# A change to a kernel

A Trainium2 kernel in raw Bass. Each change is traced through the code before it is run; then its result is given, and at the end why.

## The inputs

The reference program's inputs, by name, type and shape:

~~~text
x: float32 [8, 256, 128]
ctx_1024: float32 [8, 512, 128]
mask_1x1xSxS2_ff0: float32 [1, 1, 256, 512]
L0_xattn_Wq: float32 [128, 128]
L0_xattn_Wk: float32 [128, 128]
L0_xattn_Wv: float32 [128, 128]
L0_xattn_Wo: float32 [128, 128]
L0_ffn_gate_w: float32 [16, 128]
L0_ffn_bias_e: float32 [16]
L0_ffn_up_w: float32 [16, 64, 128]
L0_ffn_down_w: float32 [16, 128, 64]
L0_ffn_shared_up: float32 [256, 128]
L0_ffn_shared_down: float32 [128, 256]
L1_xattn_W: float32 [128, 256]
L1_xattn_b: float32 [128]
L1_ffn_w_router: float32 [128, 8]
L1_ffn_w_up: float32 [7, 128, 512]
L1_ffn_w_gate: float32 [7, 128, 512]
L1_ffn_w_down: float32 [7, 512, 128]
L1_ffn_ws_up: float32 [128, 512]
L1_ffn_ws_gate: float32 [128, 512]
L1_ffn_ws_down: float32 [512, 128]
L2_xattn_Wq: float32 [128, 128]
L2_xattn_bq: float32 [128]
L2_xattn_Aq: float32 [16, 128]
L2_xattn_Bq: float32 [128, 16]
L2_xattn_Wf: float32 [256, 128]
L2_xattn_bf: float32 [256]
L2_xattn_Af: float32 [16, 128]
L2_xattn_Bf: float32 [256, 16]
L2_xattn_Wp: float32 [128, 128]
L2_xattn_bp: float32 [128]
L2_xattn_Ap: float32 [16, 128]
L2_xattn_Bp: float32 [128, 16]
L2_ffn_gate: float32 [128, 8]
L2_ffn_experts_w1: float32 [8, 128, 512]
L2_ffn_experts_w2: float32 [8, 512, 128]
L2_ffn_experts_w3: float32 [8, 128, 512]
L3_xattn_Wq: float32 [128, 128]
L3_xattn_bq: float32 [128]
L3_xattn_Wk: float32 [128, 128]
L3_xattn_bk: float32 [128]
L3_xattn_Wv: float32 [128, 128]
L3_xattn_bv: float32 [128]
L3_xattn_Wo: float32 [128, 128]
L3_xattn_bo: float32 [128]
L3_ffn_expert_sel: float32 [64, 128]
L3_ffn_keys: float32 [64, 128, 128]
L3_ffn_values: float32 [64, 128, 128]
~~~

## The kernel

This version passes the check below. Parts that the changes do not touch are left out, as marked.

~~~python
from contextlib import ExitStack
import numpy as np
import concourse.bass as bass
from concourse import mybir
F32 = mybir.dt.float32
BF16 = mybir.dt.bfloat16
F16 = mybir.dt.float16
I32 = mybir.dt.int32
U32 = mybir.dt.uint32
ACT = mybir.ActivationFunctionType
ALU = mybir.AluOpType
AX = mybir.AxisListType
ds = bass.ds
P = 128
B = 8
# ... lines 16 to 24 left out
PARTS = 3
# ... lines 26 to 30 left out
E_GATED = 8
# ... lines 32 to 35 left out
REGION = N
TABLE3 = E3 * REGION + E3 * P
ZEROS = 2048
ZERO_PIECES = 17
ROUTED_SCALE = 2.5
L0_AT = E_GATED * GATED_COLS
ZERO_AT = L0_AT + 2 * 10 * P + 16
IOTA_AT, TRI_AT, PART_AT, BEFORE_AT, FIELD_AT, CONSTS = 0, 64, 192, 193, 209, 213
class Count:
    def __init__(self, eng, sem, base=0):
        self.eng, self.sem, self.base, self.n = eng, sem, base, 0
# ... lines 47 to 49 left out
    def wait(self):
        self.eng.wait_ge(self.sem, self.base + self.n)
# ... lines 52 to 54 left out
class Core:
    def __init__(self, nc, ctx):
# ... lines 57 to 70 left out
        self.rstd = self.sb("rstd", [P, NT], F32)
        self.shift = self.sb("shift", [P, NT], F32)
        self.ctx_sum = self.sb("ctx_sum", [P, B], F32)
        self.const = self.sb("const", [P, CONSTS], F32)
        self.w0_in, self.w1_in, self.w2_in, self.w3_in = (self.sem(f"w{n}_in") for n in range(4))
        self.rows_zero = self.sem("rows_zero")
# ... lines 77 to 84 stand in the diff
        at = slice(tile, tile + 1) if isinstance(tile, int) else ds(tile, 1)
        return self.nc.vector.bn_stats(self.stats[:, at, :].rearrange("p o s -> p (o s)"), self.x[:, at, :].rearrange("p o d -> p (o d)"))
    def sb(self, name, shape, dt):
        return self.ctx.enter_context(self.nc.sbuf_tensor(name, shape, dt))
    def sem(self, name):
        return self.ctx.enter_context(self.nc.semaphore(name))
class Phase:
# ... lines 92 to 95 left out
    def sb(self, name, shape, dt):
        return self.buffers.enter_context(self.c.nc.sbuf_tensor(self.tag + name, shape, dt))
    def sem(self, name):
        s = self.signals.enter_context(self.c.nc.semaphore(self.tag + name))
        self.sems.append(s)
        return s
# ... lines 102 to 104 left out
def zero_used(c, sp):
    numbers = sorted(s.num for phase in c.used for s in phase.sems)
    while numbers:
        first = last = numbers.pop(0)
        while numbers and numbers[0] == last + 1:
            last = numbers.pop(0)
        sp.sem_clear(range(first, last + 1))
# ... lines 112 to 115 left out
def need(eng, sem, n):
    if not isinstance(n, int) or n > 0:
        eng.wait_ge(sem, n)
def norm_phase(c, n):
# ... lines 120 to 122 left out
    by = {0: ("by_dve", 3), 1: ("by_dve", 3), 2: ("by_dve", 3), 3: ("by_act", 1)}
    def tiles_of(name):
        return [t for t in range(NT) if by[t % 4][0] == name]
    with nc.Block() as block:
# ... lines 127 to 144 left out
        def _(act):
# ... lines 146 to 148 left out
            for t in tiles_of("by_act"):
                nc.scalar.activation(c.xn[:, t, :], c.x[:, TPB + t, :], ACT.Identity, bias=c.shift[:, t:t + 1],
# ... lines 151 to 163 left out
def background(c, layer, arg, sp, i):
    if layer == 0:
        cols, rows = L0_AT // 8, TABLE // 8
        sp.dma_start(c.wa[:, ds(cols * i, cols)], arg["f1_w"][:, ds(cols * i, cols)]).then_inc(c.w1_in, 16)
        zeros = c.wa[:, ZERO_AT:ZERO_AT + 1024].unsqueeze(1).to_broadcast([P, rows // 1024, 1024])
        sp.dma_start(c.rows_in[ds(rows * i, rows), :].rearrange("(p n r) d -> p n (r d)", p=P, r=8), zeros).then_inc(c.rows_zero, 16)
# ... lines 170 to 176 stand in the diff
def attention_phase(c, layer, arg):
    nc = c.nc
    causal = layer == 2
    keys = 2 * P if causal else CTX
    kt_n = keys // P
    NA = NB = 1 if causal else 2
    SPAN = 384 if causal else 1024
    scale = float(D) ** -0.5
    tag = f"a{layer}_"
    with Phase(c, tag) as ph:
        sb, sem = ph.sb, ph.sem
# ... lines 188 to 204 left out
        k_dram = nc.dram_tensor(tag + "k_dram", [2, SLOTS, P, keys], BF16)
        q_dram = nc.dram_tensor(tag + "q_dram", [2, SLOTS, P, TOK], BF16)
# ... lines 207 to 210 left out
            E = sb("E", [P, EBUFS, SPAN], F32)
# ... lines 212 to 237 left out
        loaded, mask_in = sem("loaded"), sem("mask_in")
# ... lines 239 to 244 left out
        full_k, full_q, full_v = sem("full_k"), sem("full_q"), sem("full_v")
# ... lines 246 to 257 left out
        def reach(eng, s, n):
            if n > 0:
                eng.wait_ge(s, n)
# ... lines 261 to 265 left out
        def q_slots(b, first, n):
            return q_dram[b % 2, first:first + n].rearrange("s r k -> r s k"), q_part[:, 0:n, :]
# ... lines 268 to 275 left out
        with nc.Block() as block:
            @block.sync
            def _(sp):
                def load_ctx(b):
                    sp.dma_start(ctxT[:, b % 2, :], arg["ctxT"][:, b, 0:keys]).then_inc(ctx_in[b % 2], 16)
                def k_out(b):
                    reach(sp, parts_k, b + 1)
                    for first, n, part in ((0, 3, 0), (3, 2, 1), (5, 1, 2)):
                        sp.dma_start(k_dram[b % 2, first:first + n].rearrange("s r k -> r s k"),
                                     k_part[:, part:part + 1, :].to_broadcast([P, n, keys])).then_inc(out_k, 16)
                def q_out(b):
                    reach(sp, parts_q, b + 1)
                    for first, n in ((0, 3), (3, 2), (5, 1)):
                        sp.dma_start(*q_slots(b, first, n)).then_inc(out_q, 16)
                def parts_out(b, first=False):
                    for g in range(2):
                        reach(sp, stack[b % 2][g], 64 * (b // 2))
                    if first:
# ... lines 294 to 313 left out
                if causal:
                    load_ctx(0)
                    sp.dma_start(w[:, :, :], arg["a2_w"]).then_inc(loaded, 16)
                    sp.dma_start(lora_a[:, :, :], arg["a2_lora_a"]).then_inc(loaded, 16)
                    sp.dma_start(lora_b[:, :, :], arg["a2_lora_b"]).then_inc(loaded, 16)
                    sp.dma_start(bias_qk[:, :], arg["a2_bias_qk"]).then_inc(loaded, 16)
                    sp.dma_start(bias_row[:, :, :], arg["a2_bias_row"]).then_inc(loaded, 16)
                    sp.dma_start(bias_v[:, :], arg["a2_bias_v"]).then_inc(loaded, 16)
                    load_ctx(1)
                else:
                    xs = arg["x"].rearrange("b (t p) d -> p (b t) d", p=P)
                    sp.dma_start(c.x[:, TPB:TPB + 4, :], xs[:, 0:4, :]).then_inc(x_in[0], 16)
                    sp.dma_start(w[:, :, :], arg["a0_w"]).then_inc(loaded, 16)
# ... lines 327 to 338 left out
                parts_out(1, first=True)
# ... lines 340 to 346 left out
                for i in range(B):
# ... lines 348 to 360 left out
                    background(c, layer, arg, sp, i)
# ... lines 362 to 463 left out
            def _(dve):
# ... lines 465 to 472 left out
                def normalise_x(tiles, n):
                    first, last = tiles[0], tiles[-1] + 1
# ... lines 475 to 477 left out
                    rstd = c.rstd[:, first:last]
                    nc.vector.tensor_scalar(rstd, c.mean_var[:, first:last, 1], EPS, None, ALU.add).then_inc(var, 1)
                    dve.wait_ge(std, n + 1)
                    nc.vector.reciprocal(rstd, c.std[:, first:last]).then_inc(var, 1)
# ... lines 482 to 583 left out
            def _(act):
# ... lines 585 to 594 left out
                def keep_k(b):
# ... lines 596 to 598 left out
                    bias = bias_qk[:, 1:2] if causal else 0.0
                    nc.scalar.activation(k_part[:, 0, :], misc[:, 0:keys], ACT.Identity, bias=bias)
                    nc.scalar.activation(k_full[:, :], misc[:, 0:keys], ACT.Identity, bias=bias).then_inc(full_k, 1)
                def keep_q(b, bank=misc):
# ... lines 603 to 605 left out
                    bias = bias_q[:, :] if causal else 0.0
                    nc.scalar.activation(q_part[:, 0, :], bank[:, 0:TOK], ACT.Identity, bias=bias, scale=scale)
                    nc.scalar.activation(q_full[:, :], bank[:, 0:TOK], ACT.Identity, bias=bias, scale=scale).then_inc(full_q, 1)
                def keep_v(b, bank=misc):
                    reach(act, proj_v, b + 1)
                    reach(act, pv_done, GROUPS * (b - 1))
                    nc.scalar.copy(V[:, b % 2, :, :, 0:D], bank[:, 0:keys].rearrange("k (t h d) -> k t h d", t=kt_n, h=H)).then_inc(full_v, 1)
# ... lines 613 to 633 left out
                if causal:
                    act.wait_ge(loaded, LOADS)
                    nc.scalar.mul(bias_q[:, :], bias_qk[:, 0:1], scale).then_inc(bias_scaled, 1)
                    nc.scalar.activation(bias_vv[:, :], c.ident[:, :], ACT.Identity, bias=bias_v[:, :], scale=0.0).then_inc(bias_scaled, 1)
# ... lines 638 to 644 left out
                for first, n in ((0, 3), (3, 2), (5, 1)):
                    nc.scalar.dma_start(*q_slots(0, first, n)).then_inc(out_q, 16)
# ... lines 647 to 685 left out
            def _(pe):
# ... lines 687 to 736 left out
                def weigh_v(b, g, k):
                    G = GROUPS * b + g
                    n = H * b + 4 * g + 4
                    if k == 0:
                        reach(pe, cut_done if causal else exp_done, n if causal else NB * n)
                        reach(pe, full_v, b + 1)
                        reach(pe, norm_done, G - 1)
                    for m in range(4):
                        h = 4 * g + m
                        first = P * k if causal else 0
                        at = 2 * P * k if causal else TOK * k
                        last = nc.tensor.matmul(o_bank[G % 2][32 * m:32 * m + PVC, first:TOK], V[:, b % 2, k, h, :],
                                                E[:, h % EBUFS, at:at + TOK - first], start=(k == 0), stop=(k == kt_n - 1))
# ... lines 750 to 791 left out
                def program(masked):
# ... lines 793 to 810 left out
                    reach(pe, full_v, 1)
                    heads_together(masked, 0, 0, 0, H - LAG)
                    for i in range(B):
                        for h in range(1, H + 1):
# ... lines 815 to 840 left out
                            if h == 9 and i > 0:
                                reach(pe, full_v, min(i + 2, B))
# ... lines 843 to 846 left out
                            if h == LAG + 9 and i + 1 < B:
                                reach(pe, full_v, i + 2)
# ... lines 849 to 860 left out
                pe.wait_ge(loaded, LOADS)
# ... lines 862 to 892 left out
                        program(True)
                    with pe.Else():
                        program(False)
        release_used(c)
CHUNK = 512
NC = N // CHUNK
# ... lines 899 to 909 stand in the diff
    order = list(range(weighted, tiles)) + list(range(weighted))
    RB = 3 if gate else 12
    r = ph.sb("relu", [P, RB, CHUNK], F32)
    prod = ph.sb("prod", [P, 2, CHUNK], F32)
    hT = hidden[:, 0:2 * tiles * CHUNK].rearrange("p (b i t) -> p b i t", b=2, i=tiles)
    up_bank, side_bank, down_bank = c.bank[0:2], c.bank[2:4], c.bank[4:6]
    sides = tiles if gate else weighted
    up_done, side_done, act_done, prod_done, h_done = (ph.sem(n) for n in ("up_done", "side_done", "act_done", "prod_done", "h_done"))
    down_done, x_done = ph.sem("down_done"), ph.sem("x_done")
# ... lines 919 to 926 left out
    with nc.Block() as block:
        @block.sync
        def _(sp):
            router.loads(sp)
        @block.tensor
        def _(pe):
            def up_product(q, k):
                n, i = tiles * q + k, order[k]
                need(pe, act_done if not gate else prod_done, n - 1)
                rhs = c.xnT[:, CHUNK * (first + q):CHUNK * (first + q + 1)]
                nc.tensor.matmul(up_bank[n % 2][:, :], up[i], rhs, start=True, stop=True).then_inc(up_done, 1)
            def side_product(q, k):
# ... lines 939 to 941 left out
                rhs = c.xnT[:, CHUNK * (first + q):CHUNK * (first + q + 1)]
# ... lines 943 to 945 left out
                else:
                    lhsT, rows = router.scale_rows(i, q)
# ... lines 948 to 956 left out
            router.pe(pe)
            for q in range(chunks):
                if q == 0 and not gate:
                    for k in range(tiles):
                        up_product(q, k)
                    router.pe_weights(pe)
# ... lines 963 to 970 left out
        def _(act):
            router.act(act)
            for q in range(chunks):
                for k in range(tiles):
                    n = tiles * q + k
                    if gate:
                        act.wait_ge(side_done, n + 1)
                        need(act, h_done, n + 1 - RB)
                        nc.scalar.activation(r[:, n % RB, :], side_bank[n % 2][:, :], ACT.Silu).then_inc(act_done, 1)
                    else:
# ... lines 981 to 987 stand in the diff
        def _(dve):
            def add_to_x(q):
                dve.wait_ge(down_done, q + 1)
                xs = c.x[:, TPB + TPC * (first + q):TPB + TPC * (first + q + 1), :]
                nc.vector.tensor_tensor(xs, xs, down_bank[q % 2][:, :].rearrange("p (t d) -> p t d", t=TPC), ALU.add).then_inc(x_done, 1)
                if not gate:
                    dve.wait_ge(x_done, q + 1)
                    for t in range(TPC):
                        c.take_stats(TPB + TPC * (first + q) + t)
            router.dve(dve)
# ... lines 998 to 1015 left out
            router.dve_last(dve)
        @block.gpsimd
        def _(pool):
            router.pool(pool)
            if not gate:
                for q in range(chunks):
                    for k in range(tiles):
                        n, m = tiles * q + k, side_number(q, k)
                        need(pool, down_done, q - 1)
                        if m is None:
                            pool.wait_ge(act_done, n + 1)
                            first = r[:, n % RB, :]
                        else:
                            pool.wait_ge(prod_done, m + 1)
                            first = prod[:, m % 2, :]
                        nc.gpsimd.tensor_tensor(hT[:, q % 2, order[k], :], first, r[:, n % RB, :], ALU.mult).then_inc(h_done, 1)
class Router0:
    def __init__(self, c, ph, arg):
        self.c, self.arg = c, arg
        self.w = c.wa[:, L0_AT + 2 * HID0 * P:L0_AT + 2 * HID0 * P + E0]
        sb = ph.sb
        self.bias = sb("bias", [P, E0], F32)
# ... lines 1038 to 1050 left out
        self.weight = sb("weight", [P, NT, E0], F32)
        self.den = sb("den", [P, NT], F32)
        self.part = sb("part", [P, NT, PARTS, E0], BF16)
        self.partT = sb("partT", [PARTS * E0, N], BF16)
        self.loaded, self.logits, self.scored = ph.sem("r_loaded"), ph.sem("r_logits"), ph.sem("r_scored")
        self.step, self.ready = ph.sem("r_step"), ph.sem("r_ready")
        self.turned, self.kept, self.copied = ph.sem("r_turned"), ph.sem("r_kept"), ph.sem("r_copied")
# ... lines 1058 to 1063 stand in the diff
        for t in range(NT):
            last = nc.tensor.matmul(c.bank[7][:, E0 * t:E0 * t + E0], c.xnT[:, P * t:P * t + P], self.w, start=True, stop=True)
        last.then_inc(self.logits, 1)
    def pe_weights(self, pe):
        nc, c = self.c.nc, self.c
        pe.wait_ge(self.ready, 1)
        for t in range(NT):
            out = c.bank[6 + t // 8][:, :].bitcast(BF16)[0:PARTS * E0, P * (t % 8):P * (t % 8) + P]
            last = nc.tensor.transpose(out, self.part[:, t, :, :].rearrange("p m e -> p (m e)"), c.ident_bf[:, :])
            if t % 8 == 7:
                last.then_inc(self.turned, 1)
        pe.wait_ge(self.kept, 2)
        pe.wait_ge(self.copied, 1)
    def scale_rows(self, i, q):
        return self.spread[:, P * i:P * i + P], self.partT[:, CHUNK * q:CHUNK * q + CHUNK]
    def act(self, act):
# ... lines 1080 to 1090 stand in the diff
            act.wait_ge(self.turned, half + 1)
            nc.scalar.copy(self.partT[:, 1024 * half:1024 * half + 1024],
                           c.bank[6 + half][:, :].bitcast(BF16)[0:PARTS * E0, :]).then_inc(self.kept, 1)
    def dve_last(self, dve): pass
    def pool(self, pool):
        self.c.nc.gpsimd.memset(self.c.wb[:, 8 * 1536 - ZEROS:], 0.0).then_inc(self.c.zeros_set, 1)
        pool.wait_ge(self.loaded, 32)
        self.c.nc.gpsimd.tensor_copy(self.spread[:, :], self.spread_f[:, :]).then_inc(self.copied, 1)
    def dve(self, dve):
# ... lines 1100 to 1102 left out
        dve.wait_ge(self.loaded, 32)
        dve.wait_ge(self.scored, 1)
        step.link(v.tensor_tensor(self.sc[:, :, :], self.scores[:, :, :], self.bias[:, :].unsqueeze(1).to_broadcast([P, NT, E0]), ALU.add))
# ... lines 1106 to 1120 left out
        before = c.const[:, BEFORE_AT:BEFORE_AT + 16].rearrange("p (g h) -> p g h", g=4).unsqueeze(1).to_broadcast([P, NT, 4, 4])
# ... lines 1122 to 1146 left out
        part = [self.part[:, :, m, :] for m in range(PARTS)]
        step.link(v.tensor_copy(part[0], weight))
        step.link(v.tensor_tensor(weight, weight, part[0], ALU.subtract))
        step.link(v.tensor_copy(part[1], weight))
        v.tensor_tensor(part[2], weight, part[1], ALU.subtract).then_inc(self.ready, 1)
def layer0_ffn(c, arg):
    with Phase(c, "f0_") as ph:
        router = Router0(c, ph, arg)
        up = [c.wa[:, L0_AT + P * i:L0_AT + P * i + P] for i in range(HID0)]
        down = [c.wa[:, L0_AT + P * (HID0 + i):L0_AT + P * (HID0 + i) + P] for i in range(HID0)]
        dense_block(c, ph, up, None, down, 8, router, c.wb)
# ... lines 1158 to 1182 stand in the diff
                pe.wait_ge(rows_ready, 1)
                for t in range(NT):
                    out = c.bank[t // 4][:, P * (t % 4):P * (t % 4) + P]
                    nc.tensor.matmul(out, c.xnT[:, P * t:P * t + P], w[:, 0, :], start=True, stop=False)
                    nc.tensor.matmul(out, one_hot[:, t // TPB, :], rows[:, :], start=False, stop=True).then_inc(out_done, 1)
            @block.scalar
            def _(act):
# ... lines 1190 to 1196 stand in the diff
                    dve.wait_ge(out_done, 4 * (q + 1))
                    xs = c.x[:, TPB + 4 * q:TPB + 4 * q + 4, :]
                    nc.vector.tensor_tensor(xs, xs, c.bank[q][:, :].rearrange("p (t d) -> p t d", t=4), ALU.add).then_inc(added, 1)
                    dve.wait_ge(added, q + 1)
                    for t in range(4):
                        c.take_stats(TPB + 4 * q + t)
class Beside:
    def __init__(self, c, pool, dve_last):
        self.c, self.pool, self.dve_last = c, pool, dve_last
    def pe(self, pe):
# ... lines 1207 to 1213 stand in the diff
        at = (E_GATED - 1) * GATED_COLS
        gate, up, down = ([c.wa[:, at + skip + P * i:at + skip + P * i + P] for i in range(4)] for skip in (0, HID, 2 * HID))
        dense_block(c, ph, up, gate, down, 0, Beside(c, pool, dve_last), c.wa[:, L0_AT:], first, chunks)
class Routes3:
    def __init__(self, c, ph, arg):
        self.c, self.arg, self.E, self.K, self.last = c, arg, E3, 4, E3 - 1
        sb, sem = ph.sb, ph.sem
        E, K = self.E, self.K
        self.w = sb("w_router", [P, E], F32)
# ... lines 1223 to 1232 left out
        self.before = sb("before", [P, NT + 1, E], BF16)
# ... lines 1234 to 1253 left out
        self.loaded, self.step, self.const_bf = sem("r_loaded"), sem("r_step"), sem("r_const_bf")
        self.var, self.std, self.scaled = sem("r_var"), sem("r_std"), sem("r_scaled")
        self.turned, self.kept, self.logits, self.exped = sem("r_turned"), sem("r_kept"), sem("r_logits"), sem("r_exped")
        self.picked, self.ranked, self.placed, self.pos_done = sem("r_picked"), sem("r_ranked"), sem("r_placed"), sem("r_pos_done")
# ... lines 1258 to 1262 left out
    def load(self, sp):
        sp.dma_start(self.w[:, :], self.arg["e3_router"]).then_inc(self.loaded, 16)
# ... lines 1265 to 1302 left out
    def act_keep(self, act, b):
        act.wait_ge(self.turned, b + 1)
        need(act, self.logits, b - 1)
        self.c.nc.scalar.copy(self.xT[:, b % 2, :], self.turn_bank[:, 0:TOK]).then_inc(self.kept, 1)
    def pe_logits(self, pe, b):
        nc = self.c.nc
        pe.wait_ge(self.loaded, 16)
# ... lines 1310 to 1315 left out
    def act_exp(self, act, b):
        act.wait_ge(self.logits, b + 1)
        self.c.nc.scalar.activation(self.key[:, self.tiles(b), :], self.logit_bank[:, 0:TPB * self.E].rearrange("p (t e) -> p t e", t=TPB),
                                    ACT.Exp, scale=-1.0).then_inc(self.exped, 1)
    def dve_pick(self, dve, b):
        v, chain, at, E, K = self.c.nc.vector, self.chain, self.tiles(b), self.E, self.K
        key = self.key[:, at, :]
        dve.wait_ge(self.exped, b + 1)
        chain.link(v.tensor_scalar(key, key, -1.0, -1.0, ALU.mult, ALU.add))
        for t in range(TPB * b, TPB * b + TPB):
            chain.add(v.max(self.top[:, t, :], self.key[:, t, :]))
        chain.wait()
        for t in range(TPB * b, TPB * b + TPB):
            chain.add(v.max_index(self.at[:, t, :], self.top[:, t, :], self.key[:, t, :]))
        chain.wait()
        chain.link(v.tensor_copy(self.at_bf[:, at, :], self.at[:, at, 0:K]))
        need(dve, self.ranked, b - 1)
        hot, shape = self.hot[:, at, :, :], [P, TPB, K, E]
        with self.c.nc.allow_low_precision("counts up to 16 are exact"):
            chain.link(v.tensor_tensor(hot, self.iota_bf[:, :].unsqueeze(1).unsqueeze(1).to_broadcast(shape),
                                       self.at_bf[:, at, :].unsqueeze(3).to_broadcast(shape), ALU.is_equal))
            chain.link(v.tensor_tensor(self.pair[:, :, :, :], hot[:, :, 0:2, :], hot[:, :, 2:4, :], ALU.add))
            chosen = self.chosen[:, b % 2, :, :]
            chain.link(v.tensor_tensor(chosen, self.pair[:, :, 0, :], self.pair[:, :, 1, :], ALU.add))
            for t in range(TPB):
                n = TPB * b + t
                last = v.tensor_tensor(self.before[:, n + 1, :], self.before[:, n, :], chosen[:, t, :], ALU.add)
                if t < TPB - 1:
                    chain.link(last)
            last.then_inc(self.picked, 1)
            dve.wait_ge(self.picked, b + 1)
    def pe_rank(self, pe, b):
        nc, out = self.c.nc, self.rank_bank[:, 0:TPB * self.E]
        pe.wait_ge(self.const_bf, 2)
        pe.wait_ge(self.picked, b + 1)
        need(pe, self.placed, b)
        nc.tensor.matmul(out, self.tri[:, :], self.chosen[:, b % 2, :, :].rearrange("p t e -> p (t e)"), start=True, stop=False)
        nc.tensor.matmul(out, self.ones_bf[:, :], self.before[:, TPB * b:TPB * b + TPB, :].rearrange("p t e -> p (t e)"),
                         start=False, stop=True).then_inc(self.ranked, 1)
    def dve_place(self, dve, b):
        v, chain, K = self.c.nc.vector, self.chain, self.K
        dve.wait_ge(self.ranked, b + 1)
        ranks = self.rank_bank[:, 0:TPB * self.E].rearrange("p (t e) -> p t e", t=TPB)
        v.tensor_tensor(self.place[:, :, :], ranks, self.region[:, :].unsqueeze(1).to_broadcast([P, TPB, self.E]), ALU.add).then_inc(self.placed, 1)
        dve.wait_ge(self.placed, b + 1)
        chain.link(v.tensor_tensor(self.spread[:, :, :, :], self.hot[:, self.tiles(b), :, :],
                                   self.place[:, :, :].unsqueeze(2).to_broadcast([P, TPB, K, self.E]), ALU.mult))
        at = slice(TPB * K * b, TPB * K * (b + 1))
        chain.link(v.tensor_reduce(self.pos_f[:, at].rearrange("p (t k) -> p t k", t=TPB), self.spread[:, :, :, :], AX.X, ALU.add))
        v.tensor_copy(self.pos[:, at], self.pos_f[:, at]).then_inc(self.pos_done, 1)
# ... lines 1366 to 1372 stand in the diff
                pool.indirect_dma_start(out=c.rows3[:, :], out_offset=bass.IndirectOffsetOnAxis(ap=self.pos[:, K * t + j:K * t + j + 1], axis=0),
                                        in_=c.xn[:, t, :], in_offset=None).then_inc(c.scattered, 16)
    def pe_count(self, pe):
        pe.wait_ge(self.picked, NT // TPB)
        self.c.nc.tensor.matmul(self.count_bank[:, 0:self.E], self.ones_bf[:, :], self.before[:, NT, :], start=True, stop=True).then_inc(self.counted, 1)
    def dve_table(self, dve):
        nc, c, v, chain, E, cum = self.c.nc, self.c, self.c.nc.vector, self.chain, self.E, self.cum
# ... lines 1380 to 1390 left out
        part, table = c.const[:, PART_AT:PART_AT + 1], self.table_f
        chain.link(v.tensor_scalar(cum[:, 1 - now, :], cum[:, now, :], part, None, ALU.is_le))
# ... lines 1393 to 1396 left out
        chain.link(v.tensor_tensor(table[:, 2:3], part, table[:, 2:3], ALU.subtract))
# ... lines 1398 to 1414 left out
        v, chain, K, E = self.c.nc.vector, Count(dve, self.packing), self.K, self.E
# ... lines 1416 to 1424 left out
def layer3_attention(c, arg, routes):
    nc = c.nc
    KT = CTX // P
    with Phase(c, "a3_") as ph:
        sb, sem = ph.sb, ph.sem
# ... lines 1430 to 1443 left out
        loaded, biased = sem("loaded"), sem("biased")
        ctx_in = [sem(f"ctx_in{p}") for p in range(2)]
        proj_q, proj_k, proj_v = sem("proj_q"), sem("proj_k"), sem("proj_v")
        full_q, full_k, full_v = sem("full_q"), sem("full_k"), sem("full_v")
# ... lines 1448 to 1453 left out
        with nc.Block() as block:
            @block.sync
            def _(sp):
                sp.dma_start(w[:, :, :], arg["a3_w"]).then_inc(loaded, 16)
                sp.dma_start(bias_qk[:, :], arg["a3_bias_qk"]).then_inc(loaded, 16)
                sp.dma_start(bias_vo[:, :, :], arg["a3_bias_vo"]).then_inc(loaded, 16)
# ... lines 1460 to 1467 left out
            def _(pe):
                def project(b):
                    p = b % 2
                    pe.wait_ge(ctx_in[p], 16 * (b // 2) + 16)
                    need(pe, full_k, b)
                    need(pe, routes.exped, b - 2)
                    nc.tensor.matmul(k_bank[:, :], w[:, 1, :], ctxT[:, p, :], start=True, stop=True).then_inc(proj_k, 1)
                    need(pe, full_q, b)
# ... lines 1476 to 1482 stand in the diff
                def find_logits(b):
                    pe.wait_ge(full_q, b + 1)
                    pe.wait_ge(full_k, b + 1)
                    for t in range(TPB):
                        need(pe, exp_done, 2 * b + t - 1)
                        nc.tensor.matmul(l_bank[t][:, :], qT[:, b % 2, P * t:P * t + P], kT[:, b % 2, :], start=True, stop=True).then_inc(logits, 1)
# ... lines 1489 to 1495 left out
                def weigh(b):
                    pe.wait_ge(kept, 2 * b + 2)
                    pe.wait_ge(full_v, b + 1)
                    need(pe, x_done, b)
                    for k in range(KT):
                        last = nc.tensor.matmul(o_bank[:, 0:TOK], v[:, b % 2, k, :], probT[:, k, :], start=(k == 0), stop=(k == KT - 1))
                    last.then_inc(head_out, 1)
                def project_out(b):
                    pe.wait_ge(head_kept, b + 1)
                    for t in range(TPB):
                        last = nc.tensor.matmul(o_bank[:, TOK + P * t:TOK + P * t + P], headT[:, P * t:P * t + P], w[:, 3, :],
                                                start=True, stop=True)
                    last.then_inc(out_done, 1)
                pe.wait_ge(loaded, 48)
                project(0)
                find_logits(0)
                for b in range(B):
# ... lines 1513 to 1532 stand in the diff
            @block.scalar
            def _(act):
                def project(b):
                    act.wait_ge(proj_k, b + 1)
                    need(act, logits, 2 * b - 2)
                    nc.scalar.activation(kT[:, b % 2, :], k_bank[:, :], ACT.Identity, bias=bias_qk[:, 1:2]).then_inc(full_k, 1)
                    act.wait_ge(proj_q, b + 1)
                    nc.scalar.activation(qT[:, b % 2, :], q_bank[:, 0:TOK], ACT.Identity, bias=bias_q[:, :], scale=scale).then_inc(full_q, 1)
                def exps(b):
                    for t in range(TPB):
# ... lines 1543 to 1545 left out
                        nc.scalar.activation(prob[:, b % 2, t, :], l_bank[t][:, :], ACT.Exp, bias=neg_max[:, b % 2, t:t + 1],
                                             accum_out=total[:, b % 2, t:t + 1]).then_inc(exp_done, 1)
                act.wait_ge(loaded, 48)
                nc.scalar.mul(bias_q[:, :], bias_qk[:, 0:1], scale).then_inc(biased, 1)
                act.wait_ge(biased, 1)
                project(0)
                exps(0)
                for b in range(B):
                    if b >= 1:
# ... lines 1555 to 1569 stand in the diff
            @block.vector
            def _(dve):
                def keep_v(b):
                    dve.wait_ge(proj_v, b + 1)
                    need(dve, head_out, b - 1)
                    nc.vector.tensor_tensor(v[:, b % 2, :, :], v_bank[:, :].rearrange("p (t d) -> p t d", t=KT),
                                            bias_vo[:, 0:1, :].to_broadcast([P, KT, P]), ALU.add).then_inc(full_v, 1)
# ... lines 1577 to 1590 left out
                dve.wait_ge(loaded, 48)
# ... lines 1592 to 1594 left out
                for b in range(B):
                    for t in range(TPB):
                        dve.wait_ge(turned, 2 * b + t + 1)
                        need(dve, head_out, b)
                        nc.vector.tensor_copy(probT[:, :, P * t:P * t + P], p_bank[t][:, :].rearrange("p (k q) -> p k q", k=KT)).then_inc(kept, 1)
                    nc.vector.reciprocal(inverse[:, b % 2, :], total[:, b % 2, :]).then_inc(inv_done, 1)
                    if b >= 1:
# ... lines 1602 to 1616 stand in the diff
            @block.gpsimd
            def _(pool):
                pool.wait_ge(loaded, 48)
                xs = c.x[:, TPB:, :]
                nc.gpsimd.tensor_tensor(xs, xs, bias_vo[:, 1:2, :].to_broadcast([P, NT, P]), ALU.add).then_inc(bias_added, 1)
                for b in range(B):
                    routes.pool_scatter(pool, b)
def layer3(c, arg):
    with Phase(c, "r3_") as ph:
        routes = Routes3(c, ph, arg)
        layer3_attention(c, arg, routes)
        experts_phase(c, 3, arg, routes)
class Experts:
    def __init__(self, layer):
        self.layer = layer
        self.gated = layer != 3
        self.E = E3 if layer == 3 else E_GATED
        self.K = {1: 1, 2: 2, 3: 4}[layer]
        self.last = self.E - 2 if layer == 1 else self.E - 1
        self.before = {1: 0, 2: NT, 3: 3 * NT}[layer]
# ... lines 1637 to 1641 left out
def in_slots(nc, eng, T, slot, first=2):
    for k in range(first + 4):
        slot(0, k)
    with eng.Fori(4, T - 4, 4) as s:
        s = nc.s_assert_within(s, 4, T - 8, skip_runtime_bounds_check_because="the loop goes by fours")
        for k in range(first, first + 4):
            slot(s, k)
    for k in range(first, 6):
        slot(T - 4, k)
def experts_phase(c, layer, arg, routes=None):
    nc = c.nc
    m = Experts(layer)
    E, K, T, W = m.E, m.K, m.steps, m.per_step * P
    PER_SLOT = 16 if routes is None else 32
    weights, weights_in = (c.wb, c.w2_in) if layer == 2 else (c.wa, c.w1_in if layer == 1 else c.w3_in)
# ... lines 1657 to 1663 stand in the diff
            at_f = sb("at_f", [P, NT, K], F32)
            gate = sb("gate", [P, NT, K], F32)
            small = sb("small", [P, 2, NT], F32)
            at_bf = sb("at_bf", [P, NT, K], BF16)
            iota_bf = sb("iota_bf", [P, E], BF16)
            hot = sb("hot", [P, NT, K, E], BF16)
            chosen = sb("chosen", [P, NT, E], BF16)
# ... lines 1671 to 1691 left out
        BACK = 16 if layer == 1 else 8
        back = sb("back", [P, BACK, P], F32)
        rows_out = nc.dram_tensor(f"rows_out{layer}", [m.tiles * P, P], F32)
        loaded, logits_done, key_done, step_done = sem("loaded"), sem("logits_done"), sem("key_done"), sem("step_done")
# ... lines 1696 to 1710 left out
        def rows_at(eng, s, k, j):
            n = 4 * s + (4 * k + j)
            at = eng.value_load(routes.first_row[0:1, ds(n, 1)] if not isinstance(n, int) else routes.first_row[0:1, n:n + 1],
                                min_val=0, max_val=TABLE3 - P)
            return c.rows3[ds(at, P), :]
# ... lines 1716 to 1724 left out
        def gather(pool):
            for k in range(4):
                pool.wait_ge(stored[k], 16 * T // 4)
            for n in range(NT * K):
                need(pool, back_used, n - BACK + 1)
                pool.indirect_dma_start(out=back[:, n % BACK, :], out_offset=None, in_=rows_out[:, :],
                                        in_offset=bass.IndirectOffsetOnAxis(ap=pos[:, n:n + 1], axis=0)).then_inc(c.back_in[n % 8], 16)
        def combine(dve):
            for n in range(NT * K):
# ... lines 1734 to 1739 left out
                if n % K == 0 and n and layer != 3:
                    dve.wait_ge(back_used, n)
                    c.take_stats(TPB + n // K - 1)
            if layer != 3:
                dve.wait_ge(back_used, NT * K)
                c.take_stats(TPB + NT - 1)
        def route():
# ... lines 1747 to 1753 stand in the diff
                def _(pool):
                    if layer != 1:
# ... lines 1756 to 1762 stand in the diff
                    last.then_inc(logits_done, 1)
                    pe.wait_ge(const_bf, 2)
                    pe.wait_ge(sums_done, 1)
                    half = max(1, NT * E // 512)
                    per = NT // half
                    for b in range(half):
                        out = c.bank[2 + b][:, 0:per * E]
                        nc.tensor.matmul(out, tri[:, :], chosen[:, per * b:per * b + per, :].rearrange("p t e -> p (t e)"), start=True, stop=False)
                        nc.tensor.matmul(out, ones_bf[:, :], sums[:, 0, per * b:per * b + per, :].rearrange("p t e -> p (t e)"), start=False, stop=True)
# ... lines 1772 to 1779 stand in the diff
                        nc.scalar.activation(key[:, :, :], key[:, :, :], ACT.Exp).then_inc(key_done, 1)
                    if layer == 2:
                        act.wait_ge(gate_go, 1)
                        nc.scalar.activation(gate[:, :, 1], small[:, 0, :], ACT.Exp).then_inc(key_done, 1)
                @block.vector
                def _(dve):
# ... lines 1786 to 1792 left out
                    if layer == 1:
# ... lines 1794 to 1806 left out
                    if layer == 2:
# ... lines 1808 to 1816 left out
                    if layer == 1:
# ... lines 1818 to 1852 left out
                    part = NT // 4
                    for g in range(4):
                        tiles = slice(part * g, part * g + part)
                        ranks = c.bank[2 + part * g // per][:, part * g % per * E:(part * g % per + part) * E]
                        step.link(v.tensor_tensor(place[:, tiles, :], ranks.rearrange("p (t e) -> p t e", t=part),
                                                  cum[:, 2:3, :].to_broadcast([P, part, E]), ALU.add))
                        step.link(v.tensor_tensor(spread[:, tiles, :, :], hot[:, tiles, :, :],
                                                  place[:, tiles, :].unsqueeze(2).to_broadcast([P, part, K, E]), ALU.mult))
                        at_pos = slice(part * K * g, part * K * (g + 1))
                        step.link(v.tensor_reduce(pos_f[:, at_pos].rearrange("p (t k) -> p t k", t=part), spread[:, tiles, :, :], AX.X, ALU.add))
# ... lines 1863 to 1867 left out
        if layer == 1:
            layer1_shared(c, "s1_", 0, NC // 2, scatter, lambda dve: None)
        with nc.Block() as block:
            @block.sync
            def _(sp):
# ... lines 1873 to 1879 left out
                def store(s, k):
                    sp.wait_ge(y_ready, s + k + 1)
                    sp.dma_start(rows_of(rows_out, s + k), columns(y, k)).then_inc(stored[k % 4], 16)
# ... lines 1883 to 1890 left out
                in_slots(nc, sp, T, slot, first=1)
            @block.gpsimd
            def _(pool):
# ... lines 1894 to 1900 left out
                if routes is not None:
# ... lines 1902 to 1904 left out
                    in_slots(nc, pool, T, slot, first=1)
                    pool.wait_ge(routes.packing, 16)
                if layer != 1:
# ... lines 1908 to 2034 left out
            def _(dve):
# ... lines 2036 to 2060 left out
                if layer != 1:
                    combine(dve)
        if layer == 1:
# ... lines 2064 to 2082 left out
def build(nc, arg, out, phases=ALL_PHASES):
# ... lines 2084 to 2096 left out
def laid_out(inputs):
# ... lines 2098 to 2120 left out
    o["e1_router"], o["e2_router"], o["e3_router"] = a["L1_ffn_w_router"], a["L2_ffn_gate"], a["L3_ffn_expert_sel"].T
    o["a1_w"] = np.stack([a["L1_xattn_W"][:, :P].T, a["L1_xattn_W"][:, P:].T])
    o["a1_bias"] = a["L1_xattn_b"][None]
    o["one_hot8"] = np.repeat(np.eye(B, dtype=np.float32)[:, :, None], P, axis=2)
# ... lines 2125 to 2130 left out
def kernel(**inputs):
# ... lines 2132 to 2135 left out
    arg = {k: nc.dram_tensor("in_" + k, v.shape, mybir.dt.from_np(v.dtype), kind="ExternalInput").ap() for k, v in arrays.items()}
    out = nc.dram_tensor("out", (B, TOK, P), F32, kind="ExternalOutput").ap()
# ... lines 2138 to 2140 left out
~~~

## The check

Each version is built for the chip and then run in the instruction-level simulator with its race detector on. The run must end, and the outputs must be finite and agree with the reference within bounds. A version can fail by a data race, a semaphore race, a deadlock, NaN or inf, wrong values, a read of memory that it has not written, or a refusal by the build. The simulator fills memory that was never written with NaN and refuses most reads of bytes that still belong to an earlier tile.

## Change 1, to the kernel above

~~~diff
--- before.py
+++ after.py
@@ -77,8 +77,11 @@
         self.norm = {n: self.sem("norm_" + n) for n in ("stats", "var", "std", "by_dve", "by_act", "turned", "kept")}
         self.scattered, self.back_in = self.sem("scattered"), [self.sem(f"back_in{k}") for k in range(8)]
         self.rows_in = nc.dram_tensor("rows_in", [TABLE, P], F32)
-        self.rows3, self.rows3_zero = nc.dram_tensor("rows3", [TABLE3, P], F32), self.sem("rows3_zero")
+        self.rows3, self.rows3_zero = nc.dram_tensor("rows3", [TABLE3, P], F32), [self.sem(f"rows3_zero{k}") for k in range(3)]
         self.zeros_set = self.sem("zeros_set")
+        self.a1_w, self.a1_bias = self.sb("a1_w", [P, 2, P], F32), self.sb("a1_bias", [1, P], F32)
+        self.a1_one_hot, self.e1_router = self.sb("a1_one_hot", [B, B, P], F32), self.sb("e1_router", [P, E_GATED], F32)
+        self.a1_in, self.e1_in = self.sem("a1_in"), self.sem("e1_in")
         self.wiping = False
         self.bank = [ctx.enter_context(nc.psum_tensor(f"bank{i}", [P, 512], F32)) for i in range(8)]
     def take_stats(self, tile):
@@ -170,7 +173,7 @@
     else:
         if i < 2:
             cols = E_GATED * GATED_COLS // 8
-            sp.wait_ge(c.rows3_zero, 16 * ZERO_PIECES)
+            wait_for_zeros(c, sp)
             sp.dma_start(c.wb[:, cols * (6 + i):cols * (7 + i)], arg["f2_w"][:, cols * (6 + i):cols * (7 + i)]).then_inc(c.w2_in, 16)
         cols = 2 * P * E3 // 8
         sp.dma_start(c.wa[:, ds(cols * i, cols)], arg["f3_w"][:, ds(cols * i, cols)]).then_inc(c.w3_in, 16)
@@ -899,11 +902,15 @@
 TPC = CHUNK // P
 E0 = 16
 HID0 = 8 + 2
-def zero_pieces(c, act, first, last):
+def zero_pieces(c, sp, first, last):
     part = TABLE3 // ZERO_PIECES
     zeros = c.wb[:, E_GATED * GATED_COLS - ZEROS:].unsqueeze(1).to_broadcast([P, part // ZEROS, ZEROS])
     for n in range(first, last):
-        act.dma_start(c.rows3[part * n:part * n + part, :].rearrange("(p n r) d -> p n (r d)", p=P, r=ZEROS // P), zeros).then_inc(c.rows3_zero, 16)
+        need(sp, c.rows3_zero[n % 3], 16 * (n // 3))
+        sp.dma_start(c.rows3[part * n:part * n + part, :].rearrange("(p n r) d -> p n (r d)", p=P, r=ZEROS // P), zeros).then_inc(c.rows3_zero[n % 3], 16)
+def wait_for_zeros(c, eng):
+    for k in range(3):
+        eng.wait_ge(c.rows3_zero[k], 16 * len(range(k, ZERO_PIECES, 3)))
 def dense_block(c, ph, up, gate, down, weighted, router, hidden, first=0, chunks=NC):
     nc = c.nc
     tiles = len(up)
@@ -981,7 +988,6 @@
                         act.wait_ge(up_done, n + 1)
                         need(act, h_done, n + 1 - RB)
                         nc.scalar.activation(r[:, n % RB, :], up_bank[n % 2][:, :], ACT.Relu).then_inc(act_done, 1)
-                    router.act_beside(act, n)
                 if q == 0 and not gate:
                     router.act_weights(act)
         @block.vector
@@ -1058,6 +1064,13 @@
     def loads(self, sp):
         sp.dma_start(self.bias[:, :], self.arg["f0_bias"]).then_inc(self.loaded, 16)
         sp.dma_start(self.spread_f[:, :], self.arg["spread0"]).then_inc(self.loaded, 16)
+        c = self.c
+        sp.dma_start(c.a1_w[:, :, :], self.arg["a1_w"].rearrange("n p d -> p n d")).then_inc(c.a1_in, 16)
+        sp.dma_start(c.a1_bias[:, :], self.arg["a1_bias"]).then_inc(c.a1_in, 16)
+        sp.dma_start(c.a1_one_hot[:, :, :], self.arg["one_hot8"]).then_inc(c.a1_in, 16)
+        sp.dma_start(c.e1_router[:, :], self.arg["e1_router"]).then_inc(c.e1_in, 16)
+        sp.wait_ge(c.zeros_set, 1)
+        zero_pieces(c, sp, 0, 12)
     def pe(self, pe):
         nc, c = self.c.nc, self.c
         pe.wait_ge(c.w0_in, 16)
@@ -1080,11 +1093,6 @@
         nc, c = self.c.nc, self.c
         act.wait_ge(self.logits, 1)
         nc.scalar.activation(self.scores[:, :, :], c.bank[7][:, 0:NT * E0].rearrange("p (t e) -> p t e", t=NT), ACT.Sigmoid).then_inc(self.scored, 1)
-    def act_beside(self, act, n):
-        if n == 0:
-            act.wait_ge(self.c.zeros_set, 1)
-        if n % 3 == 0:
-            zero_pieces(self.c, act, n // 3, n // 3 + 1)
     def act_weights(self, act):
         nc, c = self.c.nc, self.c
         for half in range(2):
@@ -1158,25 +1166,21 @@
 def layer1_attention(c, arg):
     nc = c.nc
     with Phase(c, "a1_") as ph:
-        w = ph.sb("w", [P, 2, P], F32)
-        bias = ph.sb("bias", [1, P], F32)
-        one_hot = ph.sb("one_hot", [B, B, P], F32)
+        w, bias, one_hot = c.a1_w, c.a1_bias, c.a1_one_hot
         mean = ph.sb("mean", [P, B], F32)
         rows = ph.sb("rows", [B, P], F32)
-        loaded, mean_ready, rows_out, rows_ready = (ph.sem(n) for n in ("loaded", "mean", "rows_out", "rows_ready"))
+        mean_ready, rows_out, rows_ready = (ph.sem(n) for n in ("mean", "rows_out", "rows_ready"))
         out_done, added = ph.sem("out_done"), ph.sem("added")
         with nc.Block() as block:
             @block.sync
             def _(sp):
-                sp.dma_start(w[:, :, :], arg["a1_w"].rearrange("n p d -> p n d")).then_inc(loaded, 16)
-                sp.dma_start(bias[:, :], arg["a1_bias"]).then_inc(loaded, 16)
-                sp.dma_start(one_hot[:, :, :], arg["one_hot8"]).then_inc(loaded, 16)
+                zero_pieces(c, sp, 12, 15)
                 cols = E_GATED * GATED_COLS // 8
                 for n in range(6):
                     sp.dma_start(c.wb[:, cols * n:cols * n + cols], arg["f2_w"][:, cols * n:cols * n + cols]).then_inc(c.w2_in, 16)
             @block.tensor
             def _(pe):
-                pe.wait_ge(loaded, 48)
+                pe.wait_ge(c.a1_in, 48)
                 pe.wait_ge(mean_ready, 1)
                 nc.tensor.matmul(c.bank[7][0:B, 0:P], mean[:, :], w[:, 1, :], start=True, stop=False)
                 nc.tensor.matmul(c.bank[7][0:B, 0:P], c.ones[0:1, 0:B], bias[:, :], start=False, stop=True).then_inc(rows_out, 1)
@@ -1190,7 +1194,6 @@
                 nc.scalar.mul(mean[:, :], c.ctx_sum[:, :], 1.0 / CTX).then_inc(mean_ready, 1)
                 act.wait_ge(rows_out, 1)
                 nc.scalar.copy(rows[:, :], c.bank[7][0:B, 0:P]).then_inc(rows_ready, 1)
-                zero_pieces(c, act, 14, 16)
             @block.vector
             def _(dve):
                 for q in range(NT // 4):
@@ -1207,7 +1210,6 @@
         pe.wait_ge(self.c.w1_in, 16 * 8)
     def loads(self, sp): pass
     def act(self, act): pass
-    def act_beside(self, act, n): pass
     def dve(self, dve): pass
 def layer1_shared(c, tag, first, chunks, pool, dve_last):
     with Phase(c, tag) as ph:
@@ -1366,7 +1368,7 @@
     def pool_scatter(self, pool, b):
         c, K = self.c, self.K
         if b == 0:
-            pool.wait_ge(c.rows3_zero, 16 * ZERO_PIECES)
+            wait_for_zeros(c, pool)
         pool.wait_ge(self.pos_done, b + 1)
         for t in range(TPB * b, TPB * b + TPB):
             for j in range(K):
@@ -1476,7 +1478,7 @@
                     need(pe, routes.kept, b - 2)
                     nc.tensor.matmul(q_bank[:, 0:TOK], w[:, 0, :], c.xnT[:, TOK * b:TOK * b + TOK], start=True, stop=True).then_inc(proj_q, 1)
                     need(pe, full_v, b)
-                    need(pe, routes.placed, b - 2)
+                    need(pe, routes.placed, b - 3)
                     for t in range(KT):
                         last = nc.tensor.matmul(v_bank[:, P * t:P * t + P], ctxT[:, p, P * t:P * t + P], w[:, 2, :], start=True, stop=True)
                     last.then_inc(proj_v, 1)
@@ -1513,20 +1515,21 @@
                     turn(b)
                     if b < B - 1:
                         project(b + 1)
+                    weigh(b)
                     if b >= 1:
                         pe.wait_ge(full_q, min(b + 2, B))
                         routes.pe_turn(pe, b - 1)
-                    weigh(b)
+                    if b < B - 1:
+                        find_logits(b + 1)
+                    if b >= 2:
+                        pe.wait_ge(full_v, min(b + 2, B))
+                        routes.pe_rank(pe, b - 2)
+                    project_out(b)
                     if b >= 1:
                         pe.wait_ge(full_k, min(b + 2, B))
                         routes.pe_logits(pe, b - 1)
-                    if b < B - 1:
-                        find_logits(b + 1)
-                    project_out(b)
-                    if b >= 1:
-                        pe.wait_ge(full_v, min(b + 2, B))
-                        routes.pe_rank(pe, b - 1)
                 routes.pe_turn(pe, B - 1)
+                routes.pe_rank(pe, B - 2)
                 routes.pe_logits(pe, B - 1)
                 routes.pe_rank(pe, B - 1)
                 routes.pe_count(pe)
@@ -1555,15 +1558,15 @@
                         routes.act_std(act, b - 1)
                     if b < B - 1:
                         project(b + 1)
-                    if b >= 1:
-                        routes.act_keep(act, b - 1)
                     act.wait_ge(head_out, b + 1)
                     need(act, out_done, b)
                     nc.scalar.copy(headT[:, :], o_bank[:, 0:TOK]).then_inc(head_kept, 1)
                     if b >= 1:
-                        routes.act_exp(act, b - 1)
+                        routes.act_keep(act, b - 1)
                     if b < B - 1:
                         exps(b + 1)
+                    if b >= 1:
+                        routes.act_exp(act, b - 1)
                 routes.act_std(act, B - 1)
                 routes.act_keep(act, B - 1)
                 routes.act_exp(act, B - 1)
@@ -1602,15 +1605,17 @@
                         routes.dve_scale(dve, b - 1)
                     if b < B - 1:
                         keep_v(b + 1)
+                    if b >= 2:
+                        routes.dve_pick(dve, b - 2)
                     if b < B - 1:
                         maxima(b + 1)
-                    if b >= 1:
-                        routes.dve_pick(dve, b - 1)
+                    if b >= 2:
+                        routes.dve_place(dve, b - 2)
                     add_to_x(b)
                     routes.dve_variance(dve, b)
-                    if b >= 1:
-                        routes.dve_place(dve, b - 1)
                 routes.dve_scale(dve, B - 1)
+                routes.dve_pick(dve, B - 2)
+                routes.dve_place(dve, B - 2)
                 routes.dve_pick(dve, B - 1)
                 routes.dve_place(dve, B - 1)
                 routes.dve_table(dve)
@@ -1657,7 +1662,7 @@
     with Phase(c, f"e{layer}_") as ph:
         sb, sem = ph.sb, ph.sem
         if routes is None:
-            w_router = sb("w_router", [P, E], F32)
+            w_router = sb("w_router", [P, E], F32) if layer != 1 else c.e1_router
             key = sb("key", [P, NT, E], F32)
             top = sb("top", [P, NT, 8], F32)
             at = sb("at", [P, NT, 8], U32)
@@ -1747,7 +1752,10 @@
             with nc.Block() as block:
                 @block.sync
                 def _(sp):
-                    sp.dma_start(w_router[:, :], arg[f"e{layer}_router"]).then_inc(loaded, 16)
+                    if layer == 1:
+                        zero_pieces(c, sp, 15, ZERO_PIECES)
+                    else:
+                        sp.dma_start(w_router[:, :], arg[f"e{layer}_router"]).then_inc(loaded, 16)
                     sp.wait_ge(owner_done, 1)
                     sp.dma_start(owner_row[:, :], owner_f[:, 1:2]).then_inc(owner_in, 16)
                 @block.gpsimd
@@ -1756,7 +1764,7 @@
                         scatter(pool)
                 @block.tensor
                 def _(pe):
-                    pe.wait_ge(loaded, 16)
+                    pe.wait_ge(c.e1_in if layer == 1 else loaded, 16)
                     for t in range(NT):
                         out = c.bank[t * E // 512][:, E * t % 512:E * t % 512 + E]
                         last = nc.tensor.matmul(out, c.xnT[:, P * t:P * t + P], w_router[:, :], start=True, stop=True)
@@ -1772,8 +1780,6 @@
                     nc.tensor.matmul(c.bank[4][:, 0:E], ones_bf[:, :], sums[:, 0, NT, :], start=True, stop=True).then_inc(counted, 1)
                 @block.scalar
                 def _(act):
-                    if layer == 1:
-                        zero_pieces(c, act, 16, ZERO_PIECES)
                     act.wait_ge(logits_done, 1)
                     if layer == 1:
                         act.wait_ge(step_done, 4)
~~~

### Trace

1. Hunks in order.
- Core: `rows3_zero` becomes three semaphores. New SBUF `a1_w`, `a1_bias`, `a1_one_hot`, `e1_router`; new `a1_in`, `e1_in`.
- `background`: one wait becomes `wait_for_zeros`.
- `zero_pieces` moves to the SP queue with a throttle; `wait_for_zeros` is new.
- `dense_block`, `Router0`, `Beside`: `act_beside` goes; `Router0.loads` gains four loads, a `zeros_set` wait and pieces 0 to 11.
- `layer1_attention`: its three loads go; SP issues pieces 12 to 14; PE waits on `a1_in`; ACT loses its pieces.
- `pool_scatter`: new wait.
- `layer3_attention`: `placed` bound b-2 becomes b-3; PE, ACT and DVE orders change.
- `experts_phase`: layer 1 uses `c.e1_router`; SP issues pieces 15 and 16; ACT loses piece 16.

2. Zero pieces: are all 17 issued once, and do the totals match? The calls cover 0..11, 12..14 and 15..16. Semaphore 0 serves n=0,3,6,9,12,15 (6), semaphore 1 serves 1,4,...,16 (6), semaphore 2 serves 2,5,8,11,14 (5). `len(range(k, 17, 3))` is 6, 6, 5, so the waits are 96, 96, 80. No count is missing.

3. Throttle: `need(sp, c.rows3_zero[n % 3], 16 * (n // 3))`. n=0..2 skip; n=3 waits for 16, piece 0; n=12 waits for 64, pieces 0,3,6,9; n=16 waits for 80 on semaphore 1, pieces 1,4,7,10,13. Can a later DMA's partial increments satisfy an earlier wait? The Trainium skill's DMA page warns of this for two DMAs in flight on one semaphore. Here each semaphore has one in flight, so each wait has a single meaning.

4. Who writes the source? `wb[:, 12288-2048:]` starts at column 10240 and is set by the Pool `memset`, which increments `zeros_set`; SP does `sp.wait_ge(c.zeros_set, 1)` before piece 0. Later pieces follow on SP. Hidden activations use `2*10*512 = 10240` columns, ending exactly there. The six f2 loads end at 9216. The last two f2 loads overwrite zeros, but i=0 waits for all pieces first. The memset precedes Pool's wait on `loaded`, and SP issues both `loaded` DMAs before its own wait, so no cycle appears.

5. Early parameters: `a1_in` receives three DMAs, and PE waits for 48 before reading `w`, `bias` and `one_hot`. `e1_in` receives one, and PE waits for 16 before the layer 1 logits. Shapes match: `[P, 2, P]`, `[1, P]`, `[B, B, P]`, and `[P, 8]` with E=8. The buffers are persistent, so no earlier tile owns them. For layer 2, `w_router` and `loaded` remain. Whether a left-out line in `route` also waits on `loaded` in layer 1 is not visible; the printed consumer is PE and it was changed.

6. Space: 1024 + 512 + 4096 + 32 = 5664 bytes per partition are now permanent, against the same buffers formerly held only inside phases. The remaining totals are left out, so a refusal can be neither shown nor excluded.

7. ACT order without its DMAs: `act_weights` and the attention copies needed nothing from them. On ACT in `route`, the first wait is now `logits_done`, which PE supplies. SP must finish pieces 15 and 16's waits before `owner_done`; both depend only on earlier DMAs. That closes.

8. Layer 3 bank guard. Is `placed >= b-3` enough before the projection writes `v_bank`? The `full_v` wait ahead of `pe_rank` suggests that rank and v share a bank. `project(b+1)` runs in PE iteration b; ranks issued so far are up to iteration b-1, that is rank(b-3). Protecting those needs placed = b-2 = (b+1)-3. For b=4: project(5) needs 2, and ranks 0 and 1 are out. For b=7 there is no projection. The old b-2 would have demanded place(b-2), which now comes after `keep_v(b+1)`; the new bound avoids that cycle.

9. The other shared guards: logits issued before project(b+1) reach b-2, count b-1, matching `need(pe, routes.exped, b - 2)` with b+1. Turns are the same with `kept`. In iteration b, `pe_turn`, `pe_rank` and `pe_logits` wait for `full_q`, `full_v`, `full_k` at min(b+2, 8), after the projection's reader. Bounds hold.

10. Deadlock, middle trip b=3. PE: turn(3), project(4), weigh(3), pe_turn(2), find_logits(4), rank(1), project_out(3), logits(2). ACT: std(2), project(4), head copy(3), keep(2), exps(4), exp(2). DVE: copies(3), scale(2), keep_v(4), pick(1), maxima(4), place(1), add_to_x(3), variance(3). pick(1) needs exp(1), done at the end of ACT trip 2 from PE logits(1). rank(1) needs pick(1), which is before maxima(4). maxima(4) needs find_logits(4), which PE issues before rank(1). exps(4) needs maxima(4). place(1) needs rank(1). project_out(3) needs the head copy. exp(2) needs logits(2), which needs keep(2), earlier on ACT. All arrows go forward.

11. First trips: b=0 and 1 issue no rank, pick or place; b=2 starts with pick(0), after exp(0) in trip 1. Last trip b=7: rank(5), logits(6). Tail PE: turn(7), rank(6), logits(7), rank(7), count. Tail DVE: scale(7), pick(6), place(6), pick(7), place(7). turn(7) needs scale(7), then rank(6) needs pick(6), then exp(7) feeds pick(7). All eight batches occur once on each engine.

12. Buffers under the lag: `chosen[b % 2]` is rewritten in pick(b) after `need(dve, self.ranked, b - 1)`, so rank(b-2) has read it. `place` and `spread` are single but DVE consumes each through linked waits before the next place. rank(b) waits `placed >= b` before overwriting ranks. `key`, `hot` and `pos` are indexed by batch. `xT[b % 2]` keeps its `logits` guard. `o_bank`: weigh(b) still waits `x_done` b, and project_out waits `head_kept`.

13. Other users of `rows3_zero` as a single semaphore: the printed ones, `background` and `pool_scatter`, are both converted, and `wait_for_zeros` is global at call time. `act_beside` has no remaining printed caller.

14. Weighing: the riskiest access is the projection's write to `v_bank` against the lagged rank read; `need(pe, routes.placed, b - 3)` counts exactly the ranks issued. The 5664 permanent bytes are the residual doubt. The forecast is a pass.

Verdict before the run: it passes the check (chance of passing: 80 in 100).

### Result

The version passed the check. It also gave the right result on a Trainium2 chip.

## Why change 1 passed

A near version failed with a semaphore race:

~~~text
SemaphoreRace: SP (I-9386) waits for semaphore $121 rows3_zero >= 16, which can be met by SP (I-9381) (incremented it to 16) and also by SP (I-9384) (incremented it to 64): on hardware the wait may pass after either.
~~~

From that version to this one:

~~~diff
--- before.py
+++ after.py
@@ -78,5 +78,5 @@
         self.scattered, self.back_in = self.sem("scattered"), [self.sem(f"back_in{k}") for k in range(8)]
         self.rows_in = nc.dram_tensor("rows_in", [TABLE, P], F32)
-        self.rows3, self.rows3_zero = nc.dram_tensor("rows3", [TABLE3, P], F32), self.sem("rows3_zero")
+        self.rows3, self.rows3_zero = nc.dram_tensor("rows3", [TABLE3, P], F32), [self.sem(f"rows3_zero{k}") for k in range(3)]
         self.zeros_set = self.sem("zeros_set")
         self.a1_w, self.a1_bias = self.sb("a1_w", [P, 2, P], F32), self.sb("a1_bias", [1, P], F32)
@@ -174,5 +174,5 @@
         if i < 2:
             cols = E_GATED * GATED_COLS // 8
-            sp.wait_ge(c.rows3_zero, 16 * ZERO_PIECES)
+            wait_for_zeros(c, sp)
             sp.dma_start(c.wb[:, cols * (6 + i):cols * (7 + i)], arg["f2_w"][:, cols * (6 + i):cols * (7 + i)]).then_inc(c.w2_in, 16)
         cols = 2 * P * E3 // 8
@@ -907,6 +907,9 @@
     zeros = c.wb[:, E_GATED * GATED_COLS - ZEROS:].unsqueeze(1).to_broadcast([P, part // ZEROS, ZEROS])
     for n in range(first, last):
-        need(sp, c.rows3_zero, 16 * (n - 3))
-        sp.dma_start(c.rows3[part * n:part * n + part, :].rearrange("(p n r) d -> p n (r d)", p=P, r=ZEROS // P), zeros).then_inc(c.rows3_zero, 16)
+        need(sp, c.rows3_zero[n % 3], 16 * (n // 3))
+        sp.dma_start(c.rows3[part * n:part * n + part, :].rearrange("(p n r) d -> p n (r d)", p=P, r=ZEROS // P), zeros).then_inc(c.rows3_zero[n % 3], 16)
+def wait_for_zeros(c, eng):
+    for k in range(3):
+        eng.wait_ge(c.rows3_zero[k], 16 * len(range(k, ZERO_PIECES, 3)))
 def dense_block(c, ph, up, gate, down, weighted, router, hidden, first=0, chunks=NC):
     nc = c.nc
@@ -1366,5 +1369,5 @@
         c, K = self.c, self.K
         if b == 0:
-            pool.wait_ge(c.rows3_zero, 16 * ZERO_PIECES)
+            wait_for_zeros(c, pool)
         pool.wait_ge(self.pos_done, b + 1)
         for t in range(TPB * b, TPB * b + TPB):
~~~

The throttle in `zero_pieces` was the place most likely to break. SP waits between pieces, so a wait must identify which piece has landed. `need(sp, c.rows3_zero[n % 3], 16 * (n // 3))` does this: before piece n is issued, every earlier piece on its semaphore is complete. Piece 3 waits for 16 while only piece 0 has used semaphore 0; piece 16 waits for 80, from pieces 1, 4, 7, 10 and 13. Three pieces may overlap, each on its own semaphore.

The near version used one semaphore and `need(sp, c.rows3_zero, 16 * (n - 3))`. Its first wait, at n=4, asks for 16 while pieces 0 to 3 may all be in flight and can bring the count to 64. The message names that wait as I-9386 and its rival increments as I-9381 (to 16) and I-9384 (to 64), likely pieces 0 and 3.

The deciding rule follows from the Trainium skill's DMA page: where a wait asks for only part of the count of the DMAs in flight, one semaphore per in-flight slot, because DMAs in flight together on one semaphore can fill each other's counts. The message agrees. The kernel before the change also had one semaphore, but its printed waits asked only for the full `16 * ZERO_PIECES`, which no subset of pieces can reach. Whether the near version harms a chip is not run.

The trace in hindsight. The forecast was right. Step 3 decided it: it asked whether partial increments could satisfy an earlier wait, and found one DMA in flight per semaphore. Step 2's totals, 96, 96 and 80, recount correctly.

Step 14 named the `v_bank` lag as the riskiest access, while the near version failed at the throttle closed in step 3. Step 8 inferred from a `full_v` wait that rank and v share a bank; the bank assignment is left out. Step 5 left open an unseen `loaded` wait in layer 1, and step 6 the space for 5664 bytes. The build and the run settle both.

To carry over. When a change adds intermediate waits to a stream of DMAs, check that every increment a wait does not count is ordered after that wait or after the increments it counts; one DMA in flight per semaphore ensures this, and a wait for the full total leaves no increment uncounted.
